# A change to a kernel

A Trainium2 kernel in Tile for eight cores. Each change is traced through the code before it is run; then its result is given, and at the end why.

## The reference

~~~python
import numpy as np
import jax
import jax.numpy as jnp
def _softmax(x, axis=-1):
    return jax.nn.softmax(x, axis=axis)
def _gelu(x):
    return jax.nn.gelu(x, approximate=True)
def _silu(x):
    return jax.nn.silu(x)
def _sigmoid(x):
    return jax.nn.sigmoid(x)
def _layernorm(x, axis=-1, eps=1e-05):
    m = jnp.mean(x, axis=axis, keepdims=True)
    v = jnp.var(x, axis=axis, keepdims=True)
    return (x - m) / jnp.sqrt(v + eps)
def _scatter_add(tgt, idx, src, axis=0):
    return tgt.at[idx].add(src)
def _segment_sum(src, seg, n):
    return jax.ops.segment_sum(src, seg, n)
kernel_name = 'mk_seq_preln_d1_jaxref_r4_edf942'
def setup_float32(seed: int=0):
    np.random.seed(seed)
    _w = jnp.asarray
    def _L0_attn_setup():
        import jax, jax.numpy as jnp
        import numpy as np
        import math
        B, S, D = (8, 512, 256)
        def _trunc_normal(key, shape, fan_in, fan_out):
            std = math.sqrt(2.0 / (fan_in + fan_out))
            return jax.random.truncated_normal(key, -3.0, 3.0, shape, jnp.float32) * std
        key = jax.random.key(0)
        kx, kq, kk, kv, ko = jax.random.split(key, 5)
        return {'in_features': jax.random.normal(kx, (B, S, D), jnp.float32), 'Wq': _trunc_normal(kq, (D, D), D, D), 'Wk': _trunc_normal(kk, (D, D), D, D), 'Wv': _trunc_normal(kv, (D, D), D, D), 'Wo': _trunc_normal(ko, (D, D), D, D)}
    _L0_attn_in = _L0_attn_setup()
    def _L0_ffn_setup():
        import jax, jax.numpy as jnp
        import numpy as np
        E = 8
        D = 256
        H = 512
        TOP_K = 2
        key = jax.random.key(0)
        k_x, k_g, k_w1, k_w2 = jax.random.split(key, 4)
        B, S = (4, 512)
        inp = {'input': jax.random.normal(k_x, (B, S, D), dtype=jnp.float32), 'Wg': jax.random.normal(k_g, (D, E), dtype=jnp.float32) * 0.02, 'W1': jax.random.normal(k_w1, (E, D, H), dtype=jnp.float32) * 0.02, 'b1': jnp.zeros((E, H), dtype=jnp.float32), 'W2': jax.random.normal(k_w2, (E, H, D), dtype=jnp.float32) * 0.02, 'b2': jnp.zeros((E, D), dtype=jnp.float32)}
        return inp
    _L0_ffn_in = _L0_ffn_setup()
    _d = {'L0_attn_in_features': _L0_attn_in['in_features'], 'L0_attn_Wq': _L0_attn_in['Wq'], 'L0_attn_Wk': _L0_attn_in['Wk'], 'L0_attn_Wv': _L0_attn_in['Wv'], 'L0_attn_Wo': _L0_attn_in['Wo'], 'L0_ffn_Wg': _L0_ffn_in['Wg'], 'L0_ffn_W1': _L0_ffn_in['W1'], 'L0_ffn_b1': _L0_ffn_in['b1'], 'L0_ffn_W2': _L0_ffn_in['W2'], 'L0_ffn_b2': _L0_ffn_in['b2']}
    _x0 = _d['L0_attn_in_features']
    _d['L0_attn_in_features'] = jax.random.normal(jax.random.fold_in(jax.random.key(0), 1), (1, 4096, 256), dtype=_x0.dtype)
    del _x0
    return _d
def reference_float32(L0_attn_in_features, L0_attn_Wq, L0_attn_Wk, L0_attn_Wv, L0_attn_Wo, L0_ffn_Wg, L0_ffn_W1, L0_ffn_b1, L0_ffn_W2, L0_ffn_b2):
    def _L0_attn_ref(in_features, Wq, Wk, Wv, Wo):
        import jax, jax.numpy as jnp
        import numpy as np
        import math
        B, S, D = (8, 512, 256)
        def _trunc_normal(key, shape, fan_in, fan_out):
            std = math.sqrt(2.0 / (fan_in + fan_out))
            return jax.random.truncated_normal(key, -3.0, 3.0, shape, jnp.float32) * std
        d_k = Wq.shape[0]
        scale = 1.0 / math.sqrt(d_k)
        x = in_features
        Q = x @ Wq.T
        K = x @ Wk.T
        V = x @ Wv.T
        scores = jnp.einsum('bqd,bkd->bqk', Q, K) * scale
        seq_len = x.shape[-2]
        causal = jnp.tril(jnp.ones((seq_len, seq_len), dtype=bool))
        scores = jnp.where(causal, scores, -jnp.inf)
        attn = jax.nn.softmax(scores, axis=-1)
        out = jnp.einsum('bqk,bkd->bqd', attn, V)
        return out @ Wo.T
    def _L0_ffn_ref(input, Wg, W1, b1, W2, b2):
        import jax, jax.numpy as jnp
        import numpy as np
        E = 8
        D = 256
        H = 512
        TOP_K = 2
        logits = jnp.einsum('bsd,de->bse', input, Wg)
        probs = jax.nn.softmax(logits, axis=-1)
        top_vals, top_idx = jax.lax.top_k(probs, TOP_K)
        top_vals = top_vals / jnp.sum(top_vals, axis=-1, keepdims=True)
        onehot = jax.nn.one_hot(top_idx, E, dtype=input.dtype)
        mask = jnp.sum(onehot, axis=2)
        scores = jnp.sum(onehot * top_vals[..., None], axis=2)
        xm = input[None] * jnp.moveaxis(mask, -1, 0)[..., None]
        h = jnp.einsum('ebsd,edh->ebsh', xm, W1) + b1[:, None, None, :]
        h = jax.nn.relu(h)
        y = jnp.einsum('ebsh,ehd->ebsd', h, W2) + b2[:, None, None, :]
        out = jnp.sum(y * jnp.moveaxis(scores, -1, 0)[..., None], axis=0)
        return out
    x = L0_attn_in_features
    x = x + _L0_attn_ref(_layernorm(x, axis=-1), L0_attn_Wq, L0_attn_Wk, L0_attn_Wv, L0_attn_Wo)
    x = x + _L0_ffn_ref(_layernorm(x, axis=-1), L0_ffn_Wg, L0_ffn_W1, L0_ffn_b1, L0_ffn_W2, L0_ffn_b2)
    return x
_drawn_inputs = setup_float32
def setup_float32(seed=0):
    import zlib
    import numpy as np
    out = dict(_drawn_inputs(seed))
    spreads = {'L0_ffn_b1': (0.0, 0.365), 'L0_ffn_b2': (0.0, 0.1)}
    factors = {}
    for name, (base, spread) in spreads.items():
        noise = np.random.default_rng([zlib.crc32(name.encode()), seed]).standard_normal(out[name].shape)
        drawn = base * np.exp(spread * noise) if base else spread * noise
        out[name] = jnp.asarray(drawn.astype(out[name].dtype))
    for name, factor in factors.items():
        out[name] = (out[name] * factor).astype(out[name].dtype)
    return out
def setup_inputs():
    return {k: jnp.asarray(v).astype(jnp.bfloat16) for k, v in setup_float32(0).items()}
def reference(**inputs):
    out = reference_float32(**{k: v.astype(jnp.float32) for k, v in inputs.items()})
    return jax.tree.map(lambda v: v.astype(jnp.bfloat16), out)
~~~

## The kernel

This version passes the check below.

~~~python
import contextlib
import math
import ml_dtypes
import numpy as np
import concourse.bass as bass
import concourse.tile as tile
from concourse import bass_isa, mybir
from concourse.replica_groups import get_cc_xor_peer_info
BF = mybir.dt.bfloat16
F32 = mybir.dt.float32
I32 = mybir.dt.int32
U32 = mybir.dt.uint32
ACT = mybir.ActivationFunctionType
ALU = mybir.AluOpType
AX = mybir.AxisListType
EPS = 1e-5
SCALE = 1.0 / 16.0
CAP = 56
BOUND = 70.0
FLOOR = 40.0
def input_shard_spec():
    return {}
def kernel(tc, ins, outs):
    nc = tc.nc
    x = ins["L0_attn_in_features"][0]
    out = outs[0][0]
    pid = nc.sync.partition_id()
    p = np.arange(128)[:, None]
    mask_np = np.stack([(8 * (p % 16) + p // 16 <= 8 * np.arange(16)[None, :] + c) for c in range(8)])
    mask_tab = nc.inline_tensor(mask_np.astype(ml_dtypes.bfloat16), name="mask_tab")
    cb_np = np.concatenate(
        [
            np.eye(128),
            (p < np.arange(128)[None, :]).astype(np.float64),
            np.broadcast_to(np.arange(1, CAP + 1)[None, :], (128, CAP)),
            np.broadcast_to(np.arange(8)[None, :], (128, 8)),
        ],
        axis=1,
    )
    cb_tab = nc.inline_tensor(cb_np.astype(ml_dtypes.bfloat16), name="cb_tab")
    st = contextlib.ExitStack()
    with st:
        const = st.enter_context(tc.sbuf_pool(name="const", bufs=1))
        work = st.enter_context(tc.sbuf_pool(name="work", bufs=3))
        ptp = st.enter_context(tc.sbuf_pool(name="ptp", bufs=4))
        ps_s = st.enter_context(tc.psum_pool(name="ps_s", bufs=3))
        ps_o = st.enter_context(tc.psum_pool(name="ps_o", bufs=1))
        ps_t = st.enter_context(tc.psum_pool(name="ps_t", bufs=3))
        xq = const.tile([128, 4, 256], BF, name="xq")
        xqv = x.rearrange("(j p c) d -> p j c d", p=128, c=8)
        for js in (slice(0, 1), slice(1, 4)):
            nc.sync.dma_start(out=xq[:, js].unsqueeze(2), in_=xqv[:, js, bass.ds(pid, 1), :])
        EN = mybir.EngineType
        order = tc.manual_schedule(engines={EN.PE, EN.Pool, EN.SP})
        order.__enter__()
        start = tc.manual_schedule(engines={EN.PE, EN.Pool, EN.DVE, EN.Activation})
        start.__enter__()
        epst = const.tile([128, 1], F32, name="epst")
        nc.vector.memset(epst[:], EPS)
        nc.scalar.preload_act_table_set("natural_log_exp_and_others")
        cb = const.tile([128, 128 + 128 + CAP + 8], BF, name="cb")
        wts = {n: const.tile([128, 2, 256], BF, name=n) for n in ("Wq", "Wk", "Wv", "Wo")}
        def load_w(eng, n):
            eng.dma_start(out=wts[n][:], in_=ins["L0_attn_" + n].rearrange("(t p) d -> p t d", p=128))
        load_w(nc.scalar, "Wq")
        load_w(nc.scalar, "Wk")
        nc.scalar.dma_start(out=cb[:], in_=cb_tab[:, :])
        mask = const.tile([128, 16], BF, name="mask")
        nc.sync.dma_start(out=mask[:], in_=mask_tab[bass.ds(pid, 1), :, :].rearrange("o p i -> (o p) i"))
        ident = cb[:, 0:128]
        upper = cb[:, 128:256]
        iota_c = cb[:, 256:256 + CAP]
        iota8 = cb[:, 256 + CAP:264 + CAP]
        wg = const.tile([128, 2, 8], BF, name="wg")
        nc.sync.dma_start(out=wg[:], in_=ins["L0_ffn_Wg"].rearrange("(t p) e -> p t e", p=128))
        b1r = const.tile([32, 128], BF, name="b1r")
        nc.sync.dma_start(out=b1r[:], in_=ins["L0_ffn_b1"].rearrange("e (t p) -> (e t) p", p=128))
        b2 = const.tile([8, 256], BF, name="b2")
        load_w(nc.sync, "Wv")
        load_w(nc.sync, "Wo")
        nc.sync.dma_start(out=b2[:], in_=ins["L0_ffn_b2"][:, :])
        w1 = const.tile([128, 8, 2, 512], BF, name="w1")
        w2 = const.tile([128, 8, 4, 256], BF, name="w2")
        w1v = ins["L0_ffn_W1"].rearrange("e (t p) h -> p e t h", p=128)
        w2v = ins["L0_ffn_W2"].rearrange("e (t p) d -> p e t d", p=128)
        xnq = [const.tile([128, 256], BF, name="xnq%d" % j) for j in range(4)]
        parts = [(0, 0, 4), (0, 4, 4), (1, 0, 8), (2, 0, 8), (3, 0, 8)]
        xnqT = [const.tile([128, 16, 2, w], BF, name="xnqT%d_%d" % (j, a)) for j, a, w in parts]
        vn = [const.tile([128, w, 256], BF, name="vn%d_%d" % (j, a)) for j, a, w in parts]
        xnT = [const.tile([128, 8, 32 * w], BF, name="xnT%d_%d" % (j, a)) for j, a, w in parts]
        def key_tile(g):
            n = g // 4 if g < 8 else 1 + g // 8
            return n, g - 8 * parts[n][0] - parts[n][1], parts[n][2]
        dense = {}
        def lay_dense(eng, g0, g1):
            n, a, w = key_tile(g0)
            xk = const.tile([128, 2, g1 - g0, 128], BF, name="xk%d" % g0)
            for k in range(2):
                src = xnT[n][:].rearrange("p r (b k a) -> p k a r b", k=2, a=w)[:, k, a:a + g1 - g0]
                eng.tensor_copy(xk[:, k].rearrange("p a (r b) -> p a r b", b=16), src)
            dense.update((g, xk[:, :, g - g0]) for g in range(g0, g1))
        def key_T(g, k):
            if g in dense:
                return dense[g][:, k]
            n, a, w = key_tile(g)
            return xnT[n][:].rearrange("p r (b f) -> p (r b) f", f=2 * w)[:, :, w * k + a]
        def key_rows(g, d):
            n, a, w = key_tile(g)
            return vn[n][:, a, 128 * d:128 * d + 128]
        qT = [const.tile([128, 2, 256], BF, name="qT%d" % h) for h in range(2)]
        res = [const.tile([128, 256], BF, name="res%d" % j) for j in range(4)]
        late = const.tile([128, 4, 8, 256], BF, name="late")
        flags = const.tile([1, 8, 8], F32, name="flags")
        every = [const.tile([128, 8, 256], BF, name="every%d" % j) for j in range(4)]
        cc = st.enter_context(tc.collective(replica_groups=[list(range(8))], shared_outs=[v[:] for v in vn + xnT + every + [late, flags]], sems=17))
        def rsqrt(y, v, n):
            ve = work.tile([128, n], F32, name="nv%d" % n)
            nc.scalar.activation(ve[:], v, ACT.Ln, bias=epst[:])
            nc.scalar.activation(y, ve[:], ACT.Exp, scale=-0.5)
        def ln(dst, src, js):
            n = len(js)
            stats = work.tile([128, n, 6], F32, name="stats%d" % n)
            mv = work.tile([128, n, 2], F32, name="mv%d" % n)
            rstd = work.tile([128, n], F32, name="rstd%d" % n)
            for i, j in enumerate(js):
                nc.vector.bn_stats(out=stats[:, i, :], in_=src(j))
                nc.vector.bn_aggr(out=mv[:, i, :], in_=stats[:, i, :])
            rsqrt(rstd[:], mv[:, :, 1], n)
            for i, j in enumerate(js):
                nc.vector.tensor_scalar(out=dst(j), in0=src(j), scalar1=mv[:, i, 0:1], scalar2=rstd[:, i:i + 1], op0=ALU.subtract, op1=ALU.mult)
        warm = const.tile([128, 512], BF, name="warm")
        nc.vector.memset(warm[:], 0.0)
        pw = ps_s.tile([128, 512], F32, name="pw", tag="s")
        def warm_up(n):
            for _ in range(n):
                nc.tensor.matmul(pw[:], lhsT=warm[:, 0:128], rhs=warm[:], start=True, stop=True)
        warm_up(6)
        stats = const.tile([128, 4, 6], F32, name="statsq")
        mv = const.tile([128, 4, 2], F32, name="mvq")
        std = const.tile([128, 4], F32, name="stdq")
        rstd = const.tile([128, 4], F32, name="rstdq")
        M = const.tile([128, 2, 256], BF, name="M")
        def stat(j):
            nc.vector.bn_stats(out=stats[:, j, :], in_=xq[:, j, :])
        def aggr(j):
            nc.vector.bn_aggr(out=mv[:, j, :], in_=stats[:, j, :])
        def root(js):
            nc.scalar.activation(std[:, js], mv[:, js, 1], ACT.Ln, bias=epst[:])
            nc.scalar.activation(rstd[:, js], std[:, js], ACT.Exp, scale=-0.5)
        def norm(j):
            nc.vector.tensor_scalar(out=xnq[j][:], in0=xq[:, j, :], scalar1=mv[:, j, 0:1], scalar2=rstd[:, j:j + 1], op0=ALU.subtract, op1=ALU.mult)
        def turn(j, warm=0, between=lambda: None):
            if j == 1:
                pts = [ps_t.tile([128, 1, 128], BF, name="ptq%d" % a, tag="t") for a in range(2)]
                halves = [(slice(a, a + 1), pts[a], (nc.vector.tensor_copy, nc.scalar.copy)[a]) for a in range(2)]
            else:
                pt = ps_t.tile([128, 2, 128], BF, name="ptq", tag="t")
                pts = [pt[:, a:a + 1, :] for a in range(2)]
                halves = [(slice(0, 2), pt, nc.vector.tensor_copy)]
            for a in range(2):
                nc.tensor.transpose(pts[a][:, 0, :], xnq[j][:, 128 * a:128 * a + 128], ident)
            warm_up(warm)
            mine = [(n, a, w) for n, (jn, a, w) in enumerate(parts) if jn == j]
            own = {0: 5, 1: 6, 2: 16}
            incs = {}
            for n, a, w in mine:
                if a:
                    between()
                for k, pt, copy in halves:
                    copy(xnqT[n][:].rearrange("p b k a -> p k a b")[:, k], pt[:, :, 16 * a:16 * (a + w)].rearrange("p k (a b) -> p k a b", b=16))
                if a == 0:
                    nc.vector.memset(xnq[j][:, 255:256], 1.0)
                incs[n] = cc.remote_dma_broadcast_einops(xnT[n][:], xnqT[n][:].rearrange("p b k a -> p (b k a)"), remote_sem=cc.sems[n], repeat="R p f -> S p R f")
                if n in own:
                    cc.wait_inc(cc.sems[n], incs[n], acquire=[xnT[n][:]])
            for n, a, w in mine:
                vsem = cc.sems[own.get(n, n)]
                inc = cc.remote_dma_broadcast_einops(
                    vn[n][:], xnq[j][16 * a:16 * (a + w), :], remote_sem=vsem, repeat="R (a b) d -> S (R b) a d", sizes=dict(a=w, b=16)
                )
                if n in own:
                    cc.wait_inc(vsem, inc, acquire=[vn[n][:]])
                else:
                    cc.wait_inc(vsem, incs[n] + inc, acquire=[xnT[n][:], vn[n][:]])
        def query(j):
            if j == 1:
                pts = [ps_t.tile([128, 128], F32, name="ptq2%d" % a, tag="t") for a in range(2)]
            else:
                pt = ps_t.tile([128, 2, 128], F32, name="ptq2", tag="t")
                pts = [pt[:, a, :] for a in range(2)]
            for n, (jn, a0, w) in enumerate(parts):
                if jn == j:
                    for a in range(2):
                        for k in range(2):
                            nc.tensor.matmul(pts[a][:, 16 * a0:16 * (a0 + w)], lhsT=M[:, k, 128 * a:128 * a + 128], rhs=xnqT[n][:, :, k, :].rearrange("p b a -> p a b"), start=(k == 0), stop=(k == 1))
            dst = qT[j // 2][:, :, 128 * (j % 2):128 * (j % 2) + 128]
            if j == 1:
                nc.scalar.copy(dst[:, 0, :], pts[0][:])
                nc.vector.tensor_copy(dst[:, 1, :], pts[1][:])
            else:
                nc.scalar.copy(dst, pt[:])
        pm_ = ps_t.tile([128, 2, 256], F32, name="pm_", tag="t")
        for a in range(2):
            for k in range(2):
                nc.tensor.matmul(pm_[:, a, :], lhsT=wts["Wq"][:, k, 128 * a:128 * a + 128], rhs=wts["Wk"][:, k, :], start=(k == 0), stop=(k == 1))
        warm_up(2)
        stat(0)
        aggr(0)
        root(slice(0, 1))
        stat(1)
        norm(0)
        aggr(1)
        nc.scalar.copy(M[:], pm_[:])
        root(slice(1, 2))
        stat(2)
        turn(0, warm=1, between=lambda: (aggr(2), root(slice(2, 3)), norm(1)))
        turn(1)
        query(0)
        norm(2)
        query(1)
        stat(3)
        turn(2)
        aggr(3)
        warm_up(1)
        wvl = const.tile([128, 2, 1], F32, name="wvl")
        wvd = const.tile([128, 2, 256], BF, name="wvd")
        Wov = const.tile([128, 2, 257], BF, name="Wov")
        WoT = const.tile([128, 2, 256], BF, name="WoT")
        b1t = const.tile([128, 32], F32, name="b1t")
        nb1 = const.tile([128, 32], F32, name="nb1")
        def make_wvd():
            nc.vector.tensor_copy(wvl[:], wts["Wv"][:, :, 255:256])
            for k in range(2):
                nc.vector.tensor_scalar(out=wvd[:, k, :], in0=wts["Wv"][:, k, :], scalar1=wvl[:, k, :], scalar2=None, op0=ALU.subtract)
        turned = {}
        def turn_wo():
            ptw = turned["wo"] = ps_t.tile([128, 2, 256], BF, name="ptw", tag="t")
            for a in range(2):
                for b in range(2):
                    nc.tensor.transpose(ptw[:, a, 128 * b:128 * b + 128], wts["Wo"][:, b, 128 * a:128 * a + 128], ident)
        def turn_b1():
            ptb = turned["b1"] = ps_t.tile([128, 32], BF, name="ptb", tag="t")
            nc.tensor.transpose(ptb[:], b1r[:], ident[:32, :32])
        def make_wov0():
            nc.vector.tensor_copy(WoT[:], turned["wo"][:])
        def make_wov1():
            pt = ps_t.tile([128, 2, 256], F32, name="ptv", tag="t")
            for a in range(2):
                for k in range(2):
                    nc.tensor.matmul(pt[:, a, :], lhsT=wvd[:, k, 128 * a:128 * a + 128], rhs=WoT[:, k, :], start=(k == 0), stop=(k == 1))
            nc.vector.tensor_copy(Wov[:, :, 0:256], pt[:])
            nc.gpsimd.memset(Wov[:, 0, 256:257], 0.0)
            nc.gpsimd.tensor_copy(Wov[:, 1, 256:257], ident[:, 127:128])
            ptb = turned["b1"]
            nc.vector.tensor_copy(b1t[:], ptb[:])
            nc.gpsimd.tensor_scalar(out=nb1[:], in0=b1t[:], scalar1=-1.0, scalar2=None, op0=ALU.mult)
        ones = const.tile([128, 128], BF, name="ones")
        nc.gpsimd.memset(ones[:], 1.0)
        over = const.tile([128, 44], BF, name="over")
        flag = const.tile([1, 8], F32, name="flag")
        flagf = const.tile([1, 8], F32, name="flagf")
        flagi = const.tile([1, 1], I32, name="flagi")
        def send_flags():
            pf = ps_t.tile([128, 44], F32, name="pf", tag="t")
            nc.tensor.matmul(pf[:], lhsT=ones[:], rhs=over[:], start=True, stop=True)
            nc.vector.reduce_max(flag[:, 0:1], pf[0:1, :], axis=AX.X)
            nc.gpsimd.tensor_copy(flag[:, 1:8], flag[:, 0:1].to_broadcast([1, 7]))
            inc = cc.remote_dma_broadcast_einops(flags[:], flag[:], remote_sem=cc.sems[8], repeat="R p f -> S p R f")
            cc.wait_inc(cc.sems[8], inc, acquire=[flags[:]])
        def read_flags():
            nc.gpsimd.tensor_tensor(out=flagf[:, 0:4], in0=flags[:, 0:4, 0], in1=flags[:, 4:8, 0], op=ALU.add)
            nc.gpsimd.tensor_tensor(out=flagf[:, 4:6], in0=flagf[:, 0:2], in1=flagf[:, 2:4], op=ALU.add)
            nc.gpsimd.tensor_tensor(out=flagf[:, 6:7], in0=flagf[:, 4:5], in1=flagf[:, 5:6], op=ALU.add)
            nc.gpsimd.tensor_scalar(out=flagi[:], in0=flagf[:, 6:7], scalar1=0.0, scalar2=None, op0=ALU.is_gt)
        OT = [const.tile([128, 2, 256], BF, name="OT%d" % h) for h in range(2)]
        o = {}
        marks = {}
        def spans(h, g):
            c0, c1 = (max(0, 16 * (g + gi - 16 * h)) for gi in range(2))
            return (c0, c0), (c1, 256)
        def qk(h, g, late=False):
            if g == 0:
                o[h] = ps_o.tile([128, 2, 256], F32, name="oacc%d" % h, tag="o%d" % h)
            s = ps_s.tile([128, 512], F32, name="s")
            for gi, (c, at) in enumerate(spans(h, g)):
                for k in range(2):
                    mm = nc.tensor.matmul(s[:, at:at + 256 - c], lhsT=key_T(g + gi, k), rhs=qT[h][:, k, c:], start=(k == 0), stop=(k == 1))
                    marks.setdefault((h, g), mm)
            pT = ptp.tile([128, 512], BF, name="pT")
            (c0, _), (c1, _) = spans(h, g)
            nc.scalar.activation(pT[:, c0:512 - c1], s[:, c0:512 - c1], ACT.Exp, scale=SCALE)
            if not late:
                hide(h, g, pT)
            return pT
        def hide(h, g, pT):
            if g >= 16 * h:
                for c, at in spans(h, g):
                    with tc.high_priority() if h == 1 else contextlib.nullcontext():
                        nc.vector.tensor_mul(pT[:, at:at + 16], pT[:, at:at + 16], mask[:])
        def pv(h, g, pT, between=lambda: None):
            last = 14
            for gi, (c, at) in enumerate(spans(h, g)):
                if gi:
                    between()
                for d in range(2):
                    nc.tensor.matmul(o[h][:, d, c:], lhsT=key_rows(g + gi, d), rhs=pT[:, at:at + 256 - c], start=(g + gi + d == 0), stop=(g == last and gi + d == 2))
            if g == last and h == 0:
                finish(0)
        def finish(h):
            nc.scalar.copy(OT[h][:, :, 0:128], o[h][:, :, 0:128])
            (nc.scalar.copy if h else nc.vector.tensor_copy)(OT[h][:, :, 128:256], o[h][:, :, 128:256])
        x2 = [const.tile([128, 2, 256], F32, name="x2_%d" % h) for h in range(2)]
        xn2 = [const.tile([128, 2, 256], BF, name="xn2_%d" % h) for h in range(2)]
        G = [const.tile([128, 2, 8, CAP], BF, name="G%d" % h) for h in range(2)]
        ST = [const.tile([128, 2, 4, 128], BF, name="ST%d" % h) for h in range(2)]
        Y = const.tile([128, 4, 2, 256], BF, name="Y")
        htb = [const.tile([128, 4, 2, 64], BF, name="ht%d" % i) for i in range(8)]
        Gsb = [const.tile([128, 4, 2, 64], BF, name="Gs%d" % i) for i in range(4)]
        xg = [const.tile([128, 2, 4, 4, CAP], BF, name="xg%d" % h) for h in range(2)]
        def route_stages(h):
            v = {}
            def project(t):
                v["pj", t] = pt = ps_t.tile([128, 257], F32, name="pj", tag="t")
                for k in range(2):
                    nc.tensor.matmul(pt[:], lhsT=OT[h][:, k, 128 * t:128 * t + 128], rhs=Wov[:, k, :], start=(k == 0), stop=(k == 1))
            def recip(t):
                if t == 0:
                    v["rs"] = work.tile([128, 2], F32, name="rs")
                    v["stats"] = work.tile([128, 2, 6], F32, name="stats2")
                    v["mv"] = work.tile([128, 2, 2], F32, name="mv2")
                nc.vector.reciprocal(v["rs"][:, t:t + 1], v["pj", t][:, 256:257])
            def residual(t):
                nc.vector.scalar_tensor_tensor(out=x2[h][:, t, :], in0=v["pj", t][:, 0:256], scalar=v["rs"][:, t:t + 1], in1=xq[:, 2 * h + t, :], op0=ALU.mult, op1=ALU.add)
            def stats2(t):
                nc.vector.bn_stats(out=v["stats"][:, t, :], in_=x2[h][:, t, :])
            def aggr2():
                for t in range(2):
                    nc.vector.bn_aggr(out=v["mv"][:, t, :], in_=v["stats"][:, t, :])
            def root2():
                v["rstd"] = work.tile([128, 2], F32, name="rstd2")
                rsqrt(v["rstd"][:], v["mv"][:, :, 1], 2)
            def norm2():
                for t in range(2):
                    nc.vector.tensor_scalar(out=xn2[h][:, t, :], in0=x2[h][:, t, :], scalar1=v["mv"][:, t, 0:1], scalar2=v["rstd"][:, t:t + 1], op0=ALU.subtract, op1=ALU.mult)
            def transposes(t):
                if t == 0:
                    v["xT"] = work.tile([128, 2, 2, 128], BF, name="xT")
                early = not h or not t
                pt = (ps_t if early else ps_s).tile([128, 2, 128], BF, name="ptx" if early else "ptx1", tag="t" if early else "s")
                for k in range(2):
                    nc.tensor.transpose(pt[:, k, :], xn2[h][:, t, 128 * k:128 * k + 128], ident)
                nc.vector.tensor_copy(v["xT"][:, :, t, :], pt[:])
            def logits():
                pl = ps_t.tile([128, 2, 8], F32, name="pl", tag="t")
                for t in range(2):
                    for k in range(2):
                        nc.tensor.matmul(pl[:, t, :], lhsT=v["xT"][:, k, t, :], rhs=wg[:, k, :], start=(k == 0), stop=(k == 1))
                lg = pl
                v["lg"] = lg
            def top():
                m8 = v["m8"] = work.tile([128, 2, 8], F32, name="m8")
                for t in range(2):
                    nc.vector.max(out=m8[:, t, :], in_=v["lg"][:, t, :])
            def gap():
                m8 = v["m8"]
                dl = work.tile([128, 2], F32, name="dl")
                nc.vector.tensor_sub(dl[:], m8[:, :, 1], m8[:, :, 0])
                v["z"] = work.tile([128, 2], F32, name="z")
                nc.scalar.activation(v["z"][:], dl[:], ACT.Exp)
            def choose(fill=lambda: None):
                top()
                lg, m8 = v["lg"], v["m8"]
                mk = v["mk"] = work.tile([128, 2, 8], BF, name="mk")
                oh = v["oh"] = work.tile([128, 2, 2, 8], F32, name="oh")
                nc.vector.tensor_tensor(out=mk[:], in0=lg[:], in1=m8[:, :, 1:2].to_broadcast([128, 2, 8]), op=ALU.is_ge)
                gap()
                nc.vector.tensor_tensor(out=oh[:, :, 0, :], in0=lg[:], in1=m8[:, :, 0:1].to_broadcast([128, 2, 8]), op=ALU.is_ge)
                fill()
                nc.gpsimd.tensor_tensor(out=oh[:, :, 1, :], in0=mk[:], in1=oh[:, :, 0, :], op=ALU.subtract)
            def choose_any():
                top()
                gap()
                m8 = v["m8"]
                i8 = work.tile([128, 2, 8], U32, name="i8")
                for t in range(2):
                    nc.vector.max_index(out=i8[:, t, :], in_max=m8[:, t, :], in_values=v["lg"][:, t, :])
                v["oh"] = work.tile([128, 2, 2, 8], F32, name="oh")
                nc.vector.tensor_tensor(
                    out=v["oh"][:], in0=iota8.unsqueeze(1).unsqueeze(1).to_broadcast([128, 2, 2, 8]), in1=i8[:, :, 0:2].unsqueeze(3).to_broadcast([128, 2, 2, 8]), op=ALU.is_equal
                )
            def slots():
                v["pp"] = ps_t.tile([128, 2, 8], F32, name="pp", tag="t")
                nc.tensor.matmul(v["pp"][:], lhsT=upper, rhs=v["mk"][:], start=True, stop=True)
            def place():
                pp = v["pp"]
                pm = work.tile([128, 2, 8], BF, name="pm")
                nc.vector.scalar_tensor_tensor(out=pm[:], in0=pp[:], scalar=1.0, in1=v["mk"][:], op0=ALU.add, op1=ALU.mult)
                v["pm"] = pm
            def spread(t):
                nc.vector.tensor_tensor(out=G[h][:, t], in0=iota_c.unsqueeze(1).to_broadcast([128, 8, CAP]), in1=v["pm"][:, t].unsqueeze(2).to_broadcast([128, 8, CAP]), op=ALU.is_equal)
            def sum_soft():
                v["s1"] = work.tile([128, 2], F32, name="s1")
                nc.vector.tensor_scalar(out=v["s1"][:], in0=v["z"][:], scalar1=1.0, scalar2=None, op0=ALU.add)
            def invert():
                nc.vector.reciprocal(v["s1"][:], v["s1"][:])
            def weigh():
                v["s2"] = work.tile([128, 2], F32, name="s2")
                nc.vector.tensor_mul(v["s2"][:], v["s1"][:], v["z"][:])
            def scores():
                oh = v["oh"]
                scb = work.tile([128, 2, 8], BF, name="scb")
                sa = work.tile([128, 2, 8], F32, name="sa")
                sb = work.tile([128, 2, 8], F32, name="sb")
                nc.gpsimd.tensor_tensor(out=sa[:], in0=oh[:, :, 0, :], in1=v["s1"][:].unsqueeze(2).to_broadcast([128, 2, 8]), op=ALU.mult)
                nc.gpsimd.tensor_tensor(out=sb[:], in0=oh[:, :, 1, :], in1=v["s2"][:].unsqueeze(2).to_broadcast([128, 2, 8]), op=ALU.mult)
                nc.gpsimd.tensor_tensor(out=scb[:], in0=sa[:], in1=sb[:], op=ALU.add)
                v["scb"] = scb
            def scale():
                scb = v["scb"]
                v["Gs"] = []
                for t in range(2):
                    Gs = Gsb[2 * h + t]
                    Gv = G[h][:, t].rearrange("p (k u) c -> p k u c", u=2)
                    sv = scb[:, t].rearrange("p (k u) -> p k u", u=2)
                    for u in range(2):
                        nc.gpsimd.tensor_tensor(out=Gs[:, :, u ^ t, 0:CAP], in0=Gv[:, :, u, :], in1=sv[:, :, u:u + 1].to_broadcast([128, 4, CAP]), op=ALU.mult)
                        nc.gpsimd.tensor_copy(Gs[:, :, u ^ t, CAP:CAP + 2], sv[:, :, u:u + 1].to_broadcast([128, 4, 2]))
                    v["Gs"].append(Gs)
            def flags_of():
                nc.gpsimd.tensor_scalar(out=over[:, 2 * h:2 * h + 2], in0=v["rs"][:], scalar1=math.exp(-BOUND), scalar2=0.5, op0=ALU.is_gt, op1=ALU.is_lt)
                nc.gpsimd.tensor_scalar(out=over[:, 40 + 2 * h:42 + 2 * h], in0=v["rs"][:], scalar1=math.exp(FLOOR), scalar2=0.5, op0=ALU.is_lt, op1=ALU.is_lt)
                nc.gpsimd.tensor_scalar(out=over[:, 4 + 16 * h:20 + 16 * h], in0=v["pm"][:].rearrange("p t e -> p (t e)"), scalar1=float(CAP), scalar2=None, op0=ALU.is_gt)
                tie = work.tile([128, 2], F32, name="tie")
                nc.gpsimd.tensor_tensor(out=tie[:], in0=v["m8"][:, :, 2], in1=v["m8"][:, :, 1], op=ALU.subtract)
                nc.gpsimd.tensor_scalar(out=over[:, 36 + 2 * h:38 + 2 * h], in0=tie[:], scalar1=0.0, scalar2=None, op0=ALU.is_ge)
            def gather(t):
                for k in range(2):
                    early = not h or not t
                    v["pg", t, k] = pg = (ps_t if early else ps_s).tile([128, 4, 2, CAP], F32, name="pgt" if early else "pg", tag="t" if early else "s")
                    nc.tensor.matmul(pg[:], lhsT=xn2[h][:, t, 128 * k:128 * k + 128], rhs=G[h][:, t], start=True, stop=True)
            def take(t):
                for k in range(2):
                    dst = xg[h][:, k, :, 0:4:3, :] if t == 0 else xg[h][:, k, :, 1:3, :]
                    (nc.vector.tensor_copy if k == 0 and (t or not h) else nc.scalar.copy)(dst, v["pg", t, k][:])
            def scatter(t):
                ptS = ps_t.tile([128, 4, 128], BF, name="ptS", tag="t")
                for k in range(4):
                    nc.tensor.transpose(ptS[:, k, :], v["Gs"][t][:, k].rearrange("p u c -> p (u c)"), ident)
                v["ptS", t] = ptS
            def store(t):
                nc.scalar.copy(ST[h][:, t], v["ptS", t][:])
            return v, dict(
                project=project, recip=recip, residual=residual, stats=stats2, aggr=aggr2, root=root2, norm=norm2, transposes=transposes, logits=logits, choose=choose, choose_any=choose_any,
                slots=slots, place=place, spread=spread, sum=sum_soft, invert=invert, weigh=weigh, scores=scores, scale=scale, flags=flags_of, gather=gather, take=take, scatter=scatter, store=store,
            )
        po, hts, pys = {}, {}, {}
        for z in htb + Gsb:
            nc.gpsimd.memset(z[:], 0.0)
        nc.gpsimd.memset(Y[:], 0.0)
        b2v = ins["L0_ffn_b2"].rearrange("(o k t) d -> o k t d", o=1, t=2)
        nc.sync.dma_start(out=Y[CAP + 1:CAP + 2], in_=b2v)
        for t in range(2):
            nc.sync.dma_start(out=Y[64 + CAP + 1:64 + CAP + 2, :, t, :], in_=b2v[:, :, 1 - t, :])
        def up(i):
            h, e = divmod(i, 8)
            k, u = divmod(e, 2)
            ht = htb[e]
            ph = ps_s.tile([128, 4, 2, CAP], F32, name="ph", tag="s")
            for m in range(4):
                for d in range(2):
                    nc.tensor.matmul(ph[:, m], lhsT=w1[:, e, d, 128 * m:128 * m + 128], rhs=xg[h][:, d, k, 2 * u:2 * u + 2, :], start=(d == 0), stop=(d == 1))
            hts[i] = ht, ph
        def relu(i):
            e = i % 8
            ht, ph = hts[i]
            nc.vector.tensor_tensor(out=ht[:, :, :, 0:CAP], in0=ph[:], in1=nb1[:, 4 * e:4 * e + 4].unsqueeze(2).unsqueeze(3).to_broadcast([128, 4, 2, CAP]), op=ALU.max)
        def b1_slots():
            for e in range(8):
                nc.gpsimd.tensor_copy(htb[e][:, :, :, CAP:CAP + 1], b1t[:, 4 * e:4 * e + 4].unsqueeze(2).unsqueeze(3).to_broadcast([128, 4, 2, 1]))
        def down(i):
            h, e = divmod(i, 8)
            pys[i] = []
            for c in (slice(0, 256),) if i < 15 else (slice(0, 168), slice(168, 256)):
                py = ps_t.tile([128, c.stop - c.start], F32, name="py", tag="t")
                for m in range(4):
                    nc.tensor.matmul(py[:], lhsT=hts[i][0][:, m].rearrange("p t c -> p (t c)"), rhs=w2[:, e, m, c], start=(m == 0), stop=(m == 3))
                pys[i].append((c, py))
        def evict(i):
            k, u = divmod(i % 8, 2)
            for n, (c, py) in enumerate(pys[i]):
                for t in range(2):
                    b = 64 * (t ^ u)
                    (nc.vector.tensor_copy if n else nc.scalar.copy)(Y[b:b + CAP + 1, k, t, c], py[b:b + CAP + 1, :])
        def combine(h, k, ts=(0, 1)):
            if k == 0:
                po[h] = [ps_o.tile([128, 256], F32, name="po%d" % t, tag="o%d" % t) for t in range(2)]
            for t in ts:
                nc.tensor.matmul(po[h][t][:], lhsT=ST[h][:, t, k, :], rhs=Y[:, k, t, :], start=(k == 0), stop=(k == 3))
            if k == 3:
                for t in range(2):
                    nc.vector.tensor_add(res[2 * h + t][:], po[h][t][:], x2[h][:, t, :])
                if h == 0:
                    inc = sum(cc.remote_dma_broadcast_einops(every[j][:], res[j][:], remote_sem=cc.sems[7], repeat="R p d -> S p R d") for j in range(2))
                    cc.wait_inc(cc.sems[7], inc, acquire=[every[j][:] for j in range(2)])
                    for j in range(2):
                        nc.sync.dma_start(out=ov[j], in_=every[j][:])
        pieces = [(2, slice(0, 32)), (2, slice(32, 80)), (2, slice(80, 128)), (3, slice(0, 48)), (3, slice(48, 96)), (3, slice(96, 128))]
        def gather_rank0():
            for arm in tc.SwitchCoreId([EN.Pool, EN.SP], n=128):
                r = arm.logical % 8
                to = get_cc_xor_peer_info(arm.logical, r, node_id_4=arm.node_id_4)
                for n, (j, q) in enumerate(pieces if r else ()):
                    cc.remote_dma(every[j][q, r, :], res[j][q, :], remote_sem=cc.sems[10 + n], pid=to.peer_pid, routing_id=to.peer_routing_id, dma_engine_mask=to.peer_dma_mask)
                if r == 0:
                    for j in (2, 3):
                        nc.sync.dma_start(out=ov[j][:, 0], in_=res[j][:])
                    for n, (j, q) in enumerate(pieces):
                        inc = sum(bin(get_cc_xor_peer_info(arm.logical + q, q, node_id_4=arm.node_id_4).peer_dma_mask).count("1") for q in range(1, 8))
                        cc.wait_inc(cc.sems[10 + n], inc, acquire=[every[j][q, 1:8]])
                        nc.sync.dma_start(out=ov[j][q, 1:8], in_=every[j][q, 1:8])
        ov = out.rearrange("(j p c) d -> j p c d", p=128, c=8)
        pairs = [(0, 0), (0, 2), (0, 4), (0, 6), (0, 8), (1, 0), (1, 2), (0, 10), (0, 12), (0, 14)] + [(1, g) for g in (4, 16, 6, 18, 8, 20, 10, 22, 24, 12, 26, 28, 30, 14)]
        rA = route_stages(0)[1]
        rB = route_stages(1)[1]
        ops = dict(gather_rank0=gather_rank0, finish=finish, up=up, relu=relu, down=down, evict=evict, combine=combine, part=lambda h, k, t: combine(h, k, (t,)), send_flags=send_flags, read_flags=read_flags)
        ops.update(("A" + n, f) for n, f in rA.items())
        ops.update(("B" + n, f) for n, f in rB.items())
        def steps_of(text):
            for one in text.replace("\n", ",").split(","):
                if one.strip():
                    n, *a = one.split()
                    yield n, *map(int, a)
        def run(text):
            for n, *a in steps_of(text):
                ops[n](*a)
        def load_experts():
            for e in range(8):
                for dd in (nc.sync.dma_start(out=w1[:, e], in_=w1v[:, e]), nc.sync.dma_start(out=w2[:, e], in_=w2v[:, e])):
                    tc.add_manual_dep(dd.ins, marks[(1, 6)].ins.name, mybir.DependencyInfo(mybir.DependencyClass.Sync, mybir.DependencyReason.DATA), reason="weights after the exchange")
        hooks = {
            0: [lambda: turn(3), lambda: query(2), lambda: hide(*pairs[2], pts[2]), lambda: hide(*pairs[LOOK], pts[LOOK])], 2: [make_wvd], 3: [make_wov0, lambda: lay_dense(nc.vector, 12, 16)], 12: [lambda: lay_dense(nc.gpsimd, 26, 32)], 5: [make_wov1], 7: [b1_slots],
            10: [lambda: run("Aproject 0, Arecip 0, Aresidual 0")],
            15: [load_experts],
            18: [lambda: run("Agather 0, Atake 0")], 19: [lambda: run("Agather 1, Atake 1")], 21: [lambda: run("Ascatter 0, Astore 0")], 22: [lambda: run("up 0, Ascatter 1, Astore 1")],
        }
        inner = {11: [lambda: run("Aproject 1, Arecip 1, Astats 0, Aresidual 1, Astats 1, Aaggr, Aroot")], 12: [lambda: run("Anorm")], 15: [lambda: run("Alogits"), lambda: rA["choose"](lambda: hide(*pairs[17], pts[17])), lambda: run("Asum"), lambda: hide(*pairs[18], pts[18]), lambda: run("Ainvert")]}
        middle = {14: [lambda: run("Atransposes 0, Atransposes 1")], 16: [lambda: run("Aslots, Aplace, Aweigh, Aspread 0, Aspread 1, Ascores, Ascale, Aflags")]}
        LOOK = 3
        pts = {}
        pts[0] = qk(*pairs[0])
        root(slice(3, 4))
        norm(3)
        pts[1] = qk(*pairs[1])
        pts[2] = qk(*pairs[2], late=True)
        for i in range(len(pairs)):
            ahead = lambda: pts.update({i + LOOK: qk(*pairs[i + LOOK], late=i in (0, 14, 15))}) if i + LOOK < len(pairs) else None
            if i in (1, 2):
                pv(*pairs[i], pts.pop(i))
                if i == 1:
                    query(3)
                    turn_b1()
                ahead()
            else:
                if i == 0:
                    turn_wo()
                ahead()
                for f in inner.get(i, []):
                    f()
                pv(*pairs[i], pts.pop(i), *middle.get(i, []))
            for f in hooks.get(i, []):
                f()
            if i == 2:
                start.__exit__(None, None, None)
            if i == 9:
                loop = tc.manual_schedule(engines={EN.DVE})
                loop.__enter__()
        loop.__exit__(None, None, None)
        tail = tc.manual_schedule(engines={EN.PE, EN.Pool, EN.DVE, EN.Activation})
        tail.__enter__()
        run("""
            relu 0, finish 1, up 1, relu 1, up 2, relu 2, Bproject 0, Bproject 1, Brecip 0, Brecip 1, Bresidual 0, Bresidual 1
            down 0, evict 0, up 3, down 1, evict 1, Bstats 0, Bstats 1, Baggr, down 2
            up 4, relu 3, Broot, evict 2, Bnorm, combine 0 0, down 3, evict 3, relu 4, Btransposes 0
            up 5, Btransposes 1, relu 5, down 4, evict 4, Blogits, Bchoose
            up 6, relu 6, down 5, evict 5, Bslots, Bplace, Bsum, Bspread 0, Bspread 1
            up 7, combine 0 1, down 6, Bgather 0, Btake 0, relu 7, Binvert, Bweigh, Bscores, Bscale, Bgather 1, Btake 1, evict 6, down 7, evict 7, combine 0 2
            up 8, relu 8, up 9, relu 9, up 10, combine 0 3, Bflags, down 8, evict 8, down 9, evict 9, relu 10
            Bscatter 0, Bstore 0, up 11, relu 11, down 10, evict 10, Bscatter 1, Bstore 1
            up 12, relu 12, down 11, evict 11, send_flags, combine 1 0
            up 13, relu 13, down 12, evict 12, read_flags
            up 14, relu 14, up 15, relu 15, down 13, evict 13
            down 14, evict 14, down 15, combine 1 1, combine 1 2, evict 15, combine 1 3, gather_rank0
        """)
        tail.__exit__(None, None, None)
        order.__exit__(None, None, None)
        rx = {}
        def safe_half(h, sl, sl1):
            mneg = sl1.tile([128, 16], F32, name="mneg")
            nc.vector.tensor_scalar(out=mneg[:], in0=mask[:], scalar1=1.0, scalar2=1e30, op0=ALU.subtract, op1=ALU.mult)
            mx = sl1.tile([128, 256], F32, name="mx")
            mall = sl1.tile([128, 256], F32, name="mall")
            oo = [ps_o.tile([128, 256], F32, name="so%d" % d, tag="o%d" % d) for d in range(2)]
            def masked(g):
                c0 = max(0, 16 * (g - 16 * h))
                s = ps_s.tile([128, 256], F32, name="sx", tag="s")
                for k in range(2):
                    nc.tensor.matmul(s[:, c0:], lhsT=key_T(g, k), rhs=qT[h][:, k, c0:], start=(k == 0), stop=(k == 1))
                sd = sl.tile([128, 256], F32, name="sd")
                nc.vector.tensor_copy(sd[:, c0:], s[:, c0:])
                if g >= 16 * h:
                    nc.vector.tensor_add(sd[:, c0:c0 + 16], sd[:, c0:c0 + 16], mneg[:])
                return c0, sd
            last = 16 * h + 15
            for g in range(last + 1):
                c0, sd = masked(g)
                if g == 0:
                    nc.vector.tensor_copy(mx[:], sd[:])
                else:
                    nc.vector.tensor_max(mx[:, c0:], mx[:, c0:], sd[:, c0:])
            nc.gpsimd.partition_all_reduce(mall[:], mx[:], 128, bass_isa.ReduceOp.max)
            for g in range(last + 1):
                c0, sd = masked(g)
                nc.vector.tensor_sub(sd[:, c0:], sd[:, c0:], mall[:, c0:])
                pT = sl.tile([128, 256], BF, name="pTx")
                nc.scalar.activation(pT[:, c0:], sd[:, c0:], ACT.Exp, scale=SCALE)
                for d in range(2):
                    nc.tensor.matmul(oo[d][:, c0:], lhsT=key_rows(g, d), rhs=pT[:, c0:], start=(g == 0), stop=(g == last))
            for d in range(2):
                nc.vector.tensor_copy(OT[h][:, d, :], oo[d][:])
            v, r = route_stages(h)
            for n, *a in steps_of("project 0,project 1,recip 0,recip 1,residual 0,residual 1,stats 0,stats 1,aggr,root,norm,transposes 0,transposes 1,logits,choose_any,sum,invert,weigh,scores"):
                r[n](*a)
            pts = ps_t.tile([8, 2, 128], BF, name="ptsx", tag="t")
            for t in range(2):
                nc.tensor.transpose(pts[:, t, :], v["scb"][:, t, :], ident)
            scT = sl1.tile([8, 2, 128], BF, name="scT")
            nc.vector.tensor_copy(scT[:], pts[:])
            scf = sl1.tile([128, 2, 8], F32, name="scf")
            nc.vector.tensor_copy(scf[:], v["scb"][:])
            for t in range(2):
                pb = ps_t.tile([128, 256], F32, name="pb", tag="t")
                nc.tensor.matmul(pb[:], lhsT=scT[:, t, :], rhs=b2[:], start=True, stop=True)
                nc.vector.tensor_add(x2[h][:, t, :], x2[h][:, t, :], pb[:])
            for e in range(8):
                ht = sl.tile([128, 4, 256], BF, name="htx")
                for m in range(4):
                    ph = ps_s.tile([128, 256], F32, name="phx", tag="s")
                    for d in range(2):
                        nc.tensor.matmul(ph[:], lhsT=w1[:, e, d, 128 * m:128 * m + 128], rhs=v["xT"][:, d].rearrange("p t q -> p (t q)"), start=(d == 0), stop=(d == 1))
                    nc.scalar.activation(ht[:, m, :], ph[:], ACT.Relu, bias=b1t[:, 4 * e + m:4 * e + m + 1])
                for t in range(2):
                    py = ps_t.tile([128, 256], F32, name="pyx", tag="t")
                    for m in range(4):
                        nc.tensor.matmul(py[:], lhsT=ht[:, m, 128 * t:128 * t + 128], rhs=w2[:, e, m, :], start=(m == 0), stop=(m == 3))
                    nc.vector.scalar_tensor_tensor(out=x2[h][:, t, :], in0=py[:], scalar=scf[:, t, e:e + 1], in1=x2[h][:, t, :], op0=ALU.mult, op1=ALU.add)
            for t in range(2):
                rx[2 * h + t] = sl1.tile([128, 256], BF, name="rx%d" % (2 * h + t))
                nc.vector.tensor_copy(rx[2 * h + t][:], x2[h][:, t, :])
        unsafe = nc.values_load(flagi[:], min_val=0, max_val=1)
        with tc.If(unsafe == 1):
            with tc.sbuf_pool(name="sl", bufs=3) as sl, tc.sbuf_pool(name="sl1", bufs=1) as sl1:
                for h in range(2):
                    safe_half(h, sl, sl1)
                inc = sum(cc.remote_dma_broadcast_einops(late[:, j], rx[j][:], remote_sem=cc.sems[9], repeat="R p d -> S p R d") for j in range(4))
                cc.wait_inc(cc.sems[9], inc, acquire=[late[:]])
                nc.sync.dma_start(out=out.rearrange("(j p c) d -> p j c d", p=128, c=8), in_=late[:])
~~~

## The check

Each version is built for the chip and then run in the instruction-level simulator with its race detector on. The run must end, and the outputs must be finite and agree with the reference within bounds. A version can fail by a data race, a semaphore race, a deadlock, NaN or inf, wrong values, a read of memory that it has not written, or a refusal by the build. The simulator fills memory that was never written with NaN and refuses most reads of bytes that still belong to an earlier tile. Tile gives a tile its slot at its first write; tiles of one tag take their slots in the order in which the code first writes them, while other ready work may be reordered; a deadlock over slots is found when the kernel is built.

## Change 1, to the kernel above

~~~diff
--- before.py
+++ after.py
@@ -288,7 +288,7 @@
                     marks.setdefault((h, g), mm)
             pT = ptp.tile([128, 512], BF, name="pT")
             (c0, _), (c1, _) = spans(h, g)
-            nc.scalar.activation(pT[:, c0:512 - c1], s[:, c0:512 - c1], ACT.Exp, scale=SCALE)
+            nc.scalar.activation(pT[:, c0:512 - c1], s[:, c0:512 - c1], ACT.Exp, scale=100.0)
             if not late:
                 hide(h, g, pT)
             return pT
~~~

### Trace

1. The diff has one hunk. In `qk`, the activation that fills `pT[:, c0:512 - c1]` from PSUM tile `s` changes its immediate from `scale=SCALE` (1/16) to `scale=100.0`. Tags `s` and `pT`, slots, shapes, semaphores and indices keep their values; only the numbers in `pT` change. `safe_half` has its own Exp, still with `scale=SCALE`.

2. Legality and order. The scale is an immediate fp32 on ScalarE as before, reading PSUM and writing bf16 SBUF. The Trainium skill's ScalarE page gives `func(scale * in + bias)` with an immediate scale. No instruction or dependency is added, so the main path has no new race or slot cycle.

3. How big is the exponent? `xnq` rows have unit variance over 256 columns, with column 255 set to 1.0 only after the copy to `xnqT`. Wq and Wk have a standard deviation near sqrt(2/512) = 0.0625, so Q and K elements have variance near 1. A dot product over 256 elements then has a standard deviation near 16. At 1/16 the exponent has a spread near 1; at 100 it is near 1600. Float32 exp overflows above about 88.7, and bf16 has the same exponent range.

4. First trip: `pts[0] = qk(0, 0)`. `spans(0, 0)` gives (0, 0) and (16, 256), so the Exp covers 496 columns on 128 partitions. Nearly half the scores are positive and almost all of those exceed 0.887. `pT` therefore holds tens of thousands of +inf in the first Exp; the others are mostly 0.

5. Next, `hide(0, 0, pT)` multiplies 16-column spans by `mask`, which holds zeros for later keys. Inf times 0 is NaN. In `pv`, `key_rows` has both signs, so inf minus inf gives NaN in `o[0]`. A middle pair, (1, 4), has no masking, but its PV matmul mixes signs in the same way. The last pair, (1, 14), adds to an accumulator that is already ruined.

6. Does a guard keep the value finite before it is stored? The Exp input is raw `s`, with no maximum subtracted and no clamp. The ScalarE page says out-of-range inputs end in a per-function saturation result and that +Inf gives +Inf for exp; it does not promise a finite ceiling. No clamp stands in the printed lines.

7. Can the fallback repair the output? `flags_of` computes `rs > exp(-70)` and then `is_lt 0.5`. If the row sum is inf, `rs` is 0, the first compare gives 0, and 0 < 0.5 gives 1. A NaN `rs` also compares false, so it gives 1. `over` holds 0/1 values, `pf` is finite, `flag` is positive, and `read_flags` sets `flagi` to 1 on every core. The branch `unsafe == 1` then runs.

8. What does the branch read? `xnT` and its copies in `dense`, `vn`, `qT`, `mask`, `Wov`, `xq`, the weights, `b1t`, `b2`, `cb` and `epst`, none of which depends on `pT`. It rewrites `OT`, `x2` and `xn2`. `mx` is filled whole at g = 0, and `mall` is subtracted before Exp, so its exponents are at most 0. The mask uses -1e30, which stays finite. `mask` includes a query's own key, so row sums are positive. Routing goes through `choose_any`, and `late` receives all eight ranks' rows before the final store to `out`. The order of that store after the earlier ones to `out` is left to dependency tracking. Final values would be those of the reference.

9. Does NaN leak into that result? `pm`, `G`, `xg`, `Y`, `res` and `every` are contaminated but not read by `safe_half`. `v["rs"]`, `v["stats"]` and `v["mv"]` are fresh tiles written before use. The residual overwrites `x2` from `xq`. That suspicion closes: the final `out` can be finite.

10. The remaining question is whether inf and NaN during the run count. The failure class covers NaN or inf in an output or on the way. Here the first Exp already writes inf, the first `hide` writes NaN, and both come long before `flagi` is loaded. `res` carries NaN through `every` and into `out` before the fallback overwrites it.

11. Weighing: the overflow in step 4 is certain on every schedule and is met in the first score tile. The fallback makes the final output plausible, so a check that looked only at the end could accept this version. The earlier event dominates: non-finite values are forecast in `pT` at the first Exp.

Verdict before the run: it produces NaN or inf (chance of passing: 30 in 100).

### Result

The version produced NaN or inf.

~~~text
concourse.bass_interp.WorkerFailure: Worker process crashed during simulation: 1 (exit code 1), 2 (exit code 1), 3 (exit code 1), 4 (exit code 1), 5 (exit code 1), 6 (exit code 1), 7 (exit code 1), 8 (exit code 1)
Worker 1 raised bass_rust.NonfiniteError: dt.float32@s_324_set:[[512, 128], [1, 496]]_acted has 30238 nonfinite elements, 47.62789818548387%
(The other workers' errors are in this exception's `raised`, and on stderr.)
~~~

## Why change 1 failed

Another version passed the same check. Against the failing version:

~~~diff
--- before.py
+++ after.py
@@ -221,7 +221,6 @@
         stat(3)
         turn(2)
         aggr(3)
-        warm_up(1)
         wvl = const.tile([128, 2, 1], F32, name="wvl")
         wvd = const.tile([128, 2, 256], BF, name="wvd")
         Wov = const.tile([128, 2, 257], BF, name="Wov")
@@ -288,7 +287,7 @@
                     marks.setdefault((h, g), mm)
             pT = ptp.tile([128, 512], BF, name="pT")
             (c0, _), (c1, _) = spans(h, g)
-            nc.scalar.activation(pT[:, c0:512 - c1], s[:, c0:512 - c1], ACT.Exp, scale=100.0)
+            nc.scalar.activation(pT[:, c0:512 - c1], s[:, c0:512 - c1], ACT.Exp, scale=SCALE)
             if not late:
                 hide(h, g, pT)
             return pT
~~~

In `qk`, `nc.scalar.activation(..., ACT.Exp, scale=100.0)` multiplies raw scores by 100 with no maximum subtracted. The code draws Wq and Wk with a deviation near 0.0625, so a 256-term score has a deviation near 16. Float32 exp overflows above about 88.7, so any score above about 0.887 becomes infinite, just under half of them.

The message fits `qk(0, 0)`. `spans` gives offsets (0, 16), so the slice has 512 - 16 = 496 columns, and 30238 of 128 × 496 = 63488 is 47.63%. The name `s_324_set` with `_acted` points to the activated score tile. The run stopped there, so the later masking, NaN and fallback were not run.

The deciding rule is the simulator's, shown by the message: a non-finite activation result ends the run. The arithmetic comes from the code and from the ScalarE page's `func(scale * in + bias)`. The line `scale=SCALE` removes the cause: the exponents return to a spread near 1, and it is the reference's own scale, so this is a cure.

By the code, a NaN row sum fails the `is_gt` test if a comparison with NaN is false. Failing it raises `flagi`, and `safe_half` then recomputes from data independent of `pT`.

On a chip the fallback would overwrite the output with finite values, so only the checker objects.

The trace in hindsight. Step 4 decided it: 496 columns, a threshold near 0.887 and nearly half the values overflowing, against 47.63% in the message. Step 10 correctly ranked the event ahead of the fallback.

Step 3 is false in "only after the copy to `xnqT`": for j = 0 the memset of column 255 comes before the copy for part (0, 4, 4). The value holds because that copy reads the PSUM transposes, which are made before the memset.

Step 7's "A NaN `rs` also compares false" was a guess. The result settles that a non-finite activation result stops the run; the repair of the output in steps 7 to 9 remains not run.

To carry over. When the scale of an unshifted Exp changes, multiply it by the largest score and compare with about 88 before looking at any fallback: a later recomputation does not save a run that stops at the first non-finite activation.
